# A change to a kernel

A Trainium2 kernel in raw Bass. Each change is traced through the code before it is run; then its result is given, and at the end why.

## The inputs

From the reference program:

~~~python
kernel_name = 'mk_recurrent_d2_jaxref_r4_41cfc6'
~~~

The reference program's inputs, by name, type and shape:

~~~text
L0_attn_x: float32 [4, 1024, 256]
L0_attn_qkv_w: float32 [256, 768]
L0_attn_qkv_b: float32 [768]
L0_attn_proj_w: float32 [256, 256]
L0_attn_proj_b: float32 [256]
L0_attn_rel_bias: float32 [127, 16]
L0_ffn_w_router: float32 [256, 32]
L0_ffn_w_gate: float32 [32, 256, 256]
L0_ffn_w_up: float32 [32, 256, 256]
L0_ffn_w_down: float32 [32, 256, 256]
L1_attn_Wq: float32 [256, 256]
L1_attn_bq: float32 [256]
L1_attn_Wk: float32 [256, 256]
L1_attn_bk: float32 [256]
L1_attn_Wv: float32 [256, 256]
L1_attn_bv: float32 [256]
L1_ffn_Wg: float32 [256, 8]
L1_ffn_bg: float32 [8]
L1_ffn_W1: float32 [8, 256, 1024]
L1_ffn_b1: float32 [8, 1024]
L1_ffn_W2: float32 [8, 1024, 256]
L1_ffn_b2: float32 [8, 256]
~~~

## The kernel

This version passes the check below. Parts that the changes do not touch are left out, as marked.

~~~python
import numpy as np
import concourse.bass as bass
from concourse import mybir
F32 = mybir.dt.float32
I32 = mybir.dt.int32
BF16 = mybir.dt.bfloat16
ALU = mybir.AluOpType
ACT = mybir.ActivationFunctionType
AX = mybir.AxisListType
P = 128
BATCH, SEQ, D = 4, 1024, 256
T = BATCH * SEQ
NT = T // P
KD = D // P
LN_EPS = 1e-5
HEADS, WIN = 16, 64
HD = D // HEADS
PAIRS = HEADS // 2
E0, F0 = 32, 256
CAP = -(-5 * T // (4 * E0))
SLOTS0 = E0 * CAP
E1, F1, TOPK = 8, 1024, 2
PAIR_SLOTS, SINGLE_SLOTS, PAIRS_BEFORE = T * TOPK // (2 * P), E1, 18
MIXED = range(PAIRS_BEFORE, PAIRS_BEFORE + SINGLE_SLOTS)
SLOT_TILES = [2] * PAIRS_BEFORE + [1, 2] * SINGLE_SLOTS + [2] * (PAIR_SLOTS - MIXED.stop)
SLOT_AT = [*range(0, 2 * MIXED.start, 2), *[at for n in MIXED for at in (2 * PAIR_SLOTS + n - MIXED.start, 2 * n)],
           *range(2 * MIXED.stop, 2 * PAIR_SLOTS, 2)]
NSLOT = len(SLOT_TILES)
# ... lines 29 to 32 left out
UNIT_EPS, TOPK_EPS = 1e-8, 1e-8
CONST_COLS = {}
def constants():
    p = np.arange(P)
    parts = [
# ... lines 38 to 42 left out
        ("iota0", np.tile(np.arange(E0), (P, 1))),
        ("iota0_low", np.tile(np.arange(E0) - E0, (P, 1))),
        ("iota1_low", np.tile(np.arange(E1) - E1, (P, 1))),
        ("token", (np.arange(NT) * P)[None, :] + p[:, None] + 1),
        ("tile_no", np.tile(np.arange(NT) + 1, (P, 1))),
        ("row_no", np.tile(np.arange(P), (P, 1))),
        ("row_aside", 3 * T + 3 * (P + 1) - 2 + np.arange(TILES1)[None, :] % 2 * P + p[:, None]),
        ("slot_start", np.tile(np.array(SLOT_AT) * P, (P, 1))),
    ]
    at = 0
# ... lines 53 to 55 left out
    const = np.concatenate([a for _, a in parts], 1).astype(np.float32)
# ... lines 57 to 59 left out
    dft = np.concatenate([np.cos(ang), -np.sin(ang), alt[:, None], np.tile(alt[:, None], (1, P))], 1)
# ... lines 61 to 66 left out
CONSTS = constants()
class Waits:
    def __init__(self, engine):
        self.engine, self.seen = engine, {}
    def wait_ge(self, sem, value):
        if self.seen.get(sem, 0) < value:
            self.engine.wait_ge(sem, value)
            self.seen[sem] = value
class Count:
    def __init__(self):
        self.n = 0
    def step(self):
        self.n += 1
        return 1
class Use:
    def __init__(self, bank, before, filled, emptied):
        self.bank, self.before, self.filled, self.emptied = bank, before, filled, emptied
class Banks:
    def __init__(self):
        self.fills, self.frees, self.use = [0] * 8, [0] * 8, {}
    def take(self, item, bank, frees=1):
        before = self.frees[bank]
        self.fills[bank] += 1
        self.frees[bank] += frees
        self.use[item] = Use(bank, before, self.fills[bank], self.frees[bank])
GT = 4 * CAP // P
GROUP = 4
UNITS, UW, UT, SR, PR0, STEPS = NT // 2, 4, 2 * P, 2, 3, 2 * NT
FIRST_TILES = 7
RR, TILES0, ROWS_AT_ONCE = 4, SLOTS0 // P, 8
FIRST_EXPERT_STEP = 8
POOL_STEPS = [*range(9), *range(50, STEPS)]
QUARTERS = NT // 4
BY_ACT = 16
def schedule0(banks):
    plan, turns = [], {"misc": 0, "gu": 0}
    def bank_of(kind):
        turns[kind] += 1
        return {"misc": (2, 3), "gu": (4, 5)}[kind][turns[kind] % 2]
    def add(what, *at):
        item = (what, *at)
        plan.append(item)
        if what in ("q", "v", "pturn", "oturn", "proj", "rows", "down"):
            banks.take(item, bank_of("misc"))
        elif what == "k":
            banks.take(item, bank_of("misc"), 2)
        elif what == "gu":
            banks.take(item, bank_of("gu"))
        elif what == "score":
            banks.take(item, at[0] % 2)
        elif what == "pv":
            banks.take((*item, 0), 6)
            banks.take((*item, 1), 7)
        elif what == "turn":
            layer, g = at
            for t in range(g, g + 8, 2):
                banks.take(("turn", layer, t // 2), (4, 5)[(t // 2) % 2])
        elif what == "logits0" and at[0] in (8, 24):
            banks.take(("logits0", at[0] // 16), 6 + at[0] // 16)
        elif what == "route0_count":
            for i in range(2):
                banks.take(("before0", i), 4 + i)
                banks.take(("total0", i), 6 + i)
        elif what == "route0_sum":
            banks.take(item, 4)
        elif what == "fold":
            for c in range(KD):
                banks.take(("wf", at[0], c), 4 + c)
        elif what == "fold_bias":
            banks.take(item, 4)
        elif what == "route1":
            banks.take(item, 4)
    def routing():
        for n in range(2):
            turned(8 * (n + 2))
            yield
        add("fold", 0)
        yield
        for n, what in enumerate(("best", "hot", "count", "put", "rows")):
            if n < 2:
                add("fold", n + 1)
            add(f"route0_{what}")
            if n == 2:
                add("fold_bias")
            yield
        add("route0_sum")
        add("route0_known")
        yield
        for what in ("get", "gate"):
            add(f"route0_{what}")
            yield
    def experts():
        add("load0_first")
        for n in range(RR):
            add("load_rows0", n)
        yield
        for n in range(GT):
            add("rows", n)
            if n % 2:
                yield
        for ex in range(E0):
            grp, j = divmod(ex, GROUP)
            add("gu", ex, 0)
            if grp + 1 < E0 // GROUP:
                for t in ((0,), (1,), (2,), (3, 4))[j]:
                    add("rows", (grp + 1) * GT + t)
            yield
            if ex:
                add("down", ex - 1)
                if 1 < ex + 1 < E0:
                    add("load_down", ex + 1)
                yield
            add("gu", ex, 1)
            if ex + 2 < E0:
                add("load_gu", ex + 2)
            yield
        add("down", E0 - 1)
        yield
    projected, to_route = set(), []
    def combination():
        add("x_again")
        for q in range(QUARTERS + 2):
            if q >= 2:
                while 4 * (q - 2) + 3 not in projected:
                    yield
                add("mix_add", q - 2)
            if q < QUARTERS:
                add("mix_gather", q)
                if q == 0:
                    yield
            if 1 <= q <= QUARTERS:
                add("mix_gate", q - 1)
            if q >= 2 and q % 2:
                g = 4 * (q - 3)
                yield
                add("stats", 1, g)
                yield
                add("norm", 1, g)
                yield
                add("turn", 1, g)
                to_route.append(g)
            elif to_route:
                add("route1", to_route.pop())
            yield
        add("route1", to_route.pop())
    def advance(generator, n=1):
        return [next(generator, generator) for _ in range(n)][-1] is generator
    route, ffn, combine = routing(), experts(), combination()
    def turned(g):
        add("turn", 0, g)
        add("logits0", g)
    add("stats", 0, 0)
    add("norm", 0, 0)
    add("stats", 0, 8)
# ... lines 221 to 224 left out
    for what in "qkv":
        add(what, 0)
    add("norm", 0, 16)
    add("logits0", 0)
    for s in range(2):
        add("score", s)
    add("stats", 0, 24)
    add("norm", 0, 24)
    turned(8)
    for s in range(STEPS + 5):
        u, g = divmod(s, UW)
        if s + 2 < STEPS:
# ... lines 237 to 254 left out
CH = 2 * P
CHUNKS, PER_BATCH = T // CH, SEQ // CH
QQ, KK, VV = 0, 1, 2
HR, FIRST_H_BANK = 3, 2
WR = 3
XR = 4
YR = 6
ROW_PARTS = range(4), range(4, 2 * NT // ROWS_AT_ONCE)
ROW_GROUPS = [(k, t) for t in range(0, NT, ROWS_AT_ONCE) for k in range(TOPK)]
DX = D + 2 * E1
XS_AT = PAIRS_BEFORE
IN_ORDER = NSLOT - 6
PASS_AT_ONCE = 2
FR, SR1, PR1 = 5, 2, 3
NO_ROW = 2 * T
def schedule1(banks):
    plan, turns = [], {"spectra": 0}
    def add(what, *at):
        item = (what, *at)
        plan.append(item)
        if what == "spectra":
            for n in (KK, VV, QQ):
                turns["spectra"] += 1
                banks.take(("spectra", at[0], n), turns["spectra"] % 2)
        elif what == "nyq_count":
            banks.take(("nyq_upto",), 2)
            banks.take(("nyq_total",), 3)
        elif what == "route1_count":
            banks.take(("before1",), 4)
            banks.take(("total1",), 5)
        elif what == "nyq_turn":
            banks.take(item, 6)
        elif what == "inverse" or item == ("rows_of", 0):
            banks.take(item, 7)
        elif what == "xg_turn":
            banks.take(item, 6)
        elif what == "w1":
            if at[0] == 0:
                for c in range(HR):
                    banks.take((*item, c), FIRST_H_BANK + c)
        elif what == "w2":
            banks.take(item, 5)
# ... lines 297 to 321 left out
    def passes(n):
        return range(QUARTERS)[PASS_AT_ONCE * (n - IN_ORDER):][:PASS_AT_ONCE] if n >= IN_ORDER else ()
# ... lines 324 to 363 left out
def build(nc, a, out):
    top, SBUF_END = [16512], 229344
    def place(name, shape, dtype=F32):
        size = 2 if dtype == BF16 else 4
        for n in shape[1:]:
            size *= n
        t = nc.alloc_sbuf_tensor_at(name, list(shape), dtype, offset=top[0])
        top[0] += -(-size // 32) * 32
        assert top[0] <= SBUF_END, (name, top[0])
        return t
    def dram(name, shape):
        return nc.dram_tensor(name, shape, F32, kind="Internal").ap()
    signal = nc.alloc_semaphore
    PS = nc.alloc_psum_tensor("PS", [P, 8, 512], F32)
    banks = Banks()
    plan0 = schedule0(banks)
    plan1 = schedule1(banks)
    use = banks.use
    full = [signal(f"bank{b}_full") for b in range(8)]
    free = [signal(f"bank{b}_free") for b in range(8)]
# ... lines 384 to 394 left out
    const = place("const", [P, CONSTS[0].shape[1]])
    C = {n: const[:, lo:hi] for n, (lo, hi) in CONST_COLS.items()}
# ... lines 397 to 404 left out
    stats = place("stats", [P, NT, 6])
# ... lines 406 to 408 left out
    NB = D + 1
    RN = E1 + 3
# ... lines 411 to 417 left out
    X = place("X", [P, NT, D])
    xn_base = top[0]
    XN = place("XN", [P, NT, D])
    after_xn = top[0]
    XT = place("XT", [P, NT // 2, KD, 2 * P])
    s_base = top[0]
    S = place("S", [P, NT, D])
# ... lines 425 to 434 left out
    first0 = place("first0", [P, NT])
# ... lines 436 to 439 left out
    logit0 = place("logit0", [P, NT, E0])
    tmp0 = place("tmp0", [P, NT, E0])
    hot0 = place("hot0", [P, NT, E0])
    totals0 = place("totals0", [P, E0, NT])
    running0 = place("running0", [P, E0, NT])
    reset0 = place("reset0", [P, E0, NT])
# ... lines 446 to 452 left out
    KB = place("KB", [P, KD, UW, 4, WIN])
    VW = 2 * HD + 1
    VB = place("VB", [P, 2, 2, PAIRS, 2, VW])
# ... lines 456 to 459 left out
    PT = place("PT", [P, 2, KD, 4, P])
    after_pt = top[0]
    inv_sum = place("inv_sum", [P, KD, 4, 2])
    O = place("O", [P, 2, PAIRS, HD])
    OT = place("OT", [P, 2, P])
# ... lines 465 to 476 left out
    best0 = place("best0", [P, NT])
# ... lines 478 to 490 left out
    prob1 = place("prob1", [P, NT, E1])
    tmp1 = place("tmp1", [P, NT, E1])
    hot1 = place("hot1", [P, TOPK, NT, E1])
    both1 = place("both1", [P, NT, E1])
    totals1 = place("totals1", [P, E1, NT])
    running1 = place("running1", [P, E1, NT])
    reset1 = place("reset1", [P, E1, NT])
    best1 = place("best1", [P, TOPK, NT])
# ... lines 499 to 543 left out
    Z = place("Z", [P, 3, 3, 2, CH])
    SQ = place("SQ", [P, 2, 3, 2, CH])
    MAG = place("MAG", [P, 3, 3, CH])
    PR = place("PR", [P, 2, 4, CH])
    RUN = place("RUN", [P, 2, 2, CH])
    U = place("U", [P, 2, 2, CH])
    s1 = place("s1", [P, 2, 2, D])
    KF = KF1
    top[0] = persistent_top
    WE = place("WE", [P, WR, WEXP])
# ... lines 554 to 581 left out
    const_in = signal("const_in")
# ... lines 583 to 591 left out
    hot0_ready, put_ready, get_ready = signal("hot0_ready"), signal("put_ready"), signal("get_ready")
    rows0_cut, hot_tile0_found, hot_tile0_ready = signal("rows0_cut"), signal("hot_tile0_found"), signal("hot_tile0_ready")
    hot_row0_ready, row0_step, rows0_known = signal("hot_row0_ready"), signal("row0_step"), signal("rows0_known")
# ... lines 595 to 609 left out
    def wait_xn(w, layer, t):
        if layer == 0 and t < BY_ACT:
            w.wait_ge(ln_xn_act, t + 1)
        else:
            w.wait_ge(ln_xn, NT * layer - BY_ACT + t + 1)
    def wait_xn0(w):
        wait_xn(w, 0, BY_ACT - 1)
        wait_xn(w, 0, NT - 1)
    def wait_fold(w):
        u = use["fold_bias",]
        w.wait_ge(full[u.bank], u.filled)
    def wait_layer0_end(w):
        u = use["proj", NT - 1]
        w.wait_ge(free[u.bank], u.emptied)
        for i in range(2):
            w.wait_ge(y0_out[i], 16 * E0)
# ... lines 626 to 650 left out
    def wait_x_free(w):
        w.wait_ge(x1_saved, 16 * QUARTERS)
        w.wait_ge(xn_saved, 16 * (NT // 8))
        last = use["turn", 1, NT // 2 - 1]
        w.wait_ge(full[last.bank], last.filled)
    def wait_rows_known(w):
        w.wait_ge(rows_ready, 3)
        w.wait_ge(weights_saved, 16)
        w.wait_ge(chosen_ready, 1)
    def wait_attn1_end(w):
        for i in range(2):
            w.wait_ge(s1_saved[i], 16 * (CHUNKS // 2))
        w.wait_ge(ran, 2 * CHUNKS)
        w.wait_ge(summed, 2 * CHUNKS)
    def wait_sums(w, n):
        w.wait_ge(y1_out, 16 * sum(SLOT_TILES[:n + 1]))
    def tensor(e):
        w = Waits(e)
        def fill_from(u):
            w.wait_ge(free[u.bank], u.before)
        def emptied(item):
            w.wait_ge(free[use[item].bank], use[item].emptied)
        def turn(layer, g):
            w.wait_ge(const_in, 16)
            for pair in range(g // 2, g // 2 + 4):
                u = use["turn", layer, pair]
                fill_from(u)
                out_v = PS[:, u.bank, :].rearrange("p (k n) -> p k n", k=KD)
                for k in range(KD):
                    for j in range(2):
                        wait_xn(w, layer, 2 * pair + j)
                        m = e.transpose(out_v[:, k, j * P:(j + 1) * P], XN[:, 2 * pair + j, k * P:(k + 1) * P], ident)
                m.then_inc(full[u.bank], 1)
        def fold(n):
            w.wait_ge(wn_in[n], 16)
            w.wait_ge(dft_in, 48)
            for c in range(KD):
                u = use["wf", n, c]
                fill_from(u)
                for k in range(KD):
                    m = e.matmul(PS[:, u.bank, 0:NB], Wn[:, n, k, c * P:(c + 1) * P], dft[:, k, 0:NB], start=k == 0,
                                 stop=k == KD - 1)
                m.then_inc(full[u.bank], 1)
        def fold_bias():
            u = use["fold_bias",]
            fill_from(u)
            for part, at in enumerate((0, P, NB)):
                for k in range(KD):
                    m = e.matmul(PS[:, u.bank, 3 * part:3 * part + 3], dft[:, k, at:at + P], bn[:, :, k], start=k == 0,
                                 stop=k == KD - 1)
            m.then_inc(full[u.bank], 1)
        for what, *at in plan0:
            if what == "turn":
                turn(*at)
            elif what == "logits0":
                g, = at
                w.wait_ge(router0_in, 16)
                for t in range(g, g + 8):
                    emptied(("turn", 0, t // 2))
                    if t % 16 == 0:
                        fill_from(use["logits0", t // 16])
                    for k in range(KD):
                        m = e.matmul(PS[:, 6 + t // 16, t % 16 * E0:(t % 16 + 1) * E0],
                                     XT[:, t // 2, k, t % 2 * P:(t % 2 + 1) * P], router0[:, k, :], start=k == 0,
                                     stop=k == KD - 1)
                if g % 16:
                    m.then_inc(full[6 + g // 16], 1)
            elif what == "route0_count":
                flat = hot0[:, :, :].rearrange("p t e -> p (t e)")
                w.wait_ge(hot0_ready, 1)
                for i in range(2):
                    for kind, of in (("before0", "before"), ("total0", "ones")):
                        u = use[kind, i]
                        fill_from(u)
                        e.matmul(PS[:, u.bank, :], C[of], flat[:, 512 * i:512 * (i + 1)], start=True,
                                 stop=True).then_inc(full[u.bank], 1)
            elif what == "route0_sum":
                u = use["route0_sum",]
                fill_from(u)
                w.wait_ge(hot_row0_ready, NT // ROWS_AT_ONCE)
                w.wait_ge(hot_tile0_ready, NT // ROWS_AT_ONCE)
                for t in range(NT):
                    m = e.matmul(PS[:, u.bank, 0:TILES0], hot_row0[:, t, :], hot_tile0[:, t, :], start=t == 0, stop=t == NT - 1)
                m.then_inc(full[u.bank], 1)
            elif what in ("q", "k"):
                unit, = at
                u = use[what, unit]
# ... lines 738 to 954 left out
    def vector(e):
        w = Waits(e)
        step, nyq_n, inv_n, bind_n = Count(), Count(), Count(), Count()
        def filled_by(u):
            w.wait_ge(full[u.bank], u.filled)
        def stats_of(layer, g):
            for t in range(g, g + 8):
                if layer == 0:
                    w.wait_ge(x_in[t // 4], 16)
                else:
                    w.wait_ge(x1_ready, t // 4 + 1)
                e.bn_stats(stats[:, t, :], X[:, t, :]).then_inc(ln_stat, 1)
                w.wait_ge(ln_stat, NT * layer + t + 1)
                m = e.bn_aggr(mean_var[:, t, :], stats[:, t, :])
            m.then_inc(ln_aggr, 1)
            nth = (NT * layer + g) // 8 + 1
            w.wait_ge(ln_aggr, nth)
            e.tensor_scalar(rstd[:, g:g + 8], mean_var[:, g:g + 8, 1], LN_EPS, None, ALU.add).then_inc(ln_var, 1)
        def normalize(layer, g):
            nth = (NT * layer + g) // 8 + 1
            w.wait_ge(ln_root, nth)
            e.reciprocal(rstd[:, g:g + 8], rstd[:, g:g + 8]).then_inc(ln_rstd, 1)
            w.wait_ge(ln_rstd, nth)
            if layer == 0 and g < BY_ACT:
                e.scalar_tensor_tensor(out=shift0[:, g:g + 8], in0=mean_var[:, g:g + 8, 0], scalar=-1.0,
                                       in1=rstd[:, g:g + 8], op0=ALU.mult, op1=ALU.mult).then_inc(ln_shift, 1)
                return
            if layer:
                wait_xn0(w)
            for t in range(g, g + 8):
                e.tensor_scalar(XN[:, t, :], X[:, t, :], mean_var[:, t, 0:1], rstd[:, t:t + 1], ALU.subtract,
                                ALU.mult).then_inc(ln_xn, 1)
        def over_experts(v, n_e):
            return v.unsqueeze(2).to_broadcast([P, NT, n_e])
        def over_tiles(v, n_e):
            return v.unsqueeze(1).to_broadcast([P, NT, n_e])
        def routed():
            w.wait_ge(route, step.n)
        def first_best(scores, best, iota_low, n_e, tmp, hot, first):
            routed()
            e.tensor_tensor(tmp, scores, over_experts(best, n_e), ALU.is_equal).then_inc(route, step.step())
            routed()
            e.scalar_tensor_tensor(out=tmp, in0=tmp, scalar=-float(n_e), in1=over_tiles(iota_low, n_e), op0=ALU.mult,
                                   op1=ALU.add).then_inc(route, step.step())
            routed()
            e.tensor_reduce(first, tmp, AX.X, ALU.min).then_inc(route, step.step())
            routed()
            e.tensor_scalar(first, first, float(n_e), None, ALU.add).then_inc(route, step.step())
            routed()
            return e.tensor_tensor(hot, over_tiles(iota_low, n_e), over_experts(first, n_e), ALU.is_equal)
        def make_reset(reset):
            e.memset(reset, 1.0).then_inc(route, step.step())
            routed()
            e.memset(reset[:, :, 0:1], 0.0).then_inc(reset_ready, 1)
        def count_before(before, totals_use, n_e, reset, nth, totals, running, pos):
            tot_te = totals.rearrange("p e t -> p t e")
            run_te = running.rearrange("p e t -> p t e")
            per = min(512 // n_e, NT)
            for i, u in enumerate(totals_use):
                filled_by(u)
                src = PS[:, u.bank, 0:per * n_e].rearrange("p (t e) -> p t e", e=n_e)
                e.tensor_copy(tot_te[:, i * per:(i + 1) * per, :], src).then_inc(free[u.bank], 1)
            for u in totals_use:
                w.wait_ge(free[u.bank], u.emptied)
            w.wait_ge(reset_ready, nth)
            flat = [v.rearrange("p e t -> p (e t)") for v in (running, reset, totals)]
            e.tensor_tensor_scan(flat[0], flat[1], flat[2], 0.0, ALU.mult, ALU.add).then_inc(route, step.step())
            routed()
            e.tensor_tensor(flat[0], flat[0], flat[2], ALU.subtract).then_inc(route, step.step())
            routed()
            for i, u in enumerate(before):
                filled_by(u)
                src = PS[:, u.bank, 0:per * n_e].rearrange("p (t e) -> p t e", e=n_e)
                e.tensor_tensor(pos[:, i * per:(i + 1) * per, :], src, run_te[:, i * per:(i + 1) * per, :],
                                ALU.add).then_inc(free[u.bank], 1)
            for u in before:
                w.wait_ge(free[u.bank], u.emptied)
        for what, *at in plan0:
            if what == "stats":
                stats_of(*at)
            elif what == "norm":
                normalize(*at)
            elif what == "route0_best":
                make_reset(reset0[:, :, :])
                for i in range(2):
                    u = use["logits0", i]
                    filled_by(u)
                    e.tensor_copy(logit0[:, 16 * i:16 * (i + 1), :],
                                  PS[:, u.bank, :].rearrange("p (t e) -> p t e", e=E0)).then_inc(free[u.bank], 1)
                for i in range(2):
                    w.wait_ge(free[6 + i], use["logits0", i].emptied)
                wait_xn0(w)
                e.tensor_reduce(best0[:, :], logit0[:, :, :], AX.X, ALU.max).then_inc(route, step.step())
            elif what == "route0_hot":
                first_best(logit0[:, :, :], best0[:, :], C["iota0_low"], E0, tmp0[:, :, :], hot0[:, :, :],
                           first0[:, :]).then_inc(hot0_ready, 1)
            elif what == "route0_count":
                count_before([use["before0", i] for i in range(2)], [use["total0", i] for i in range(2)], E0,
                             reset0[:, :, :], 1, totals0[:, :, :], running0[:, :, :], tmp0[:, :, :])
            elif what == "route0_put":
                w.wait_ge(hot0_ready, 1)
                e.tensor_tensor(tmp0[:, :, :], tmp0[:, :, :], hot0[:, :, :], ALU.mult).then_inc(route, step.step())
                routed()
                e.tensor_reduce(pos0[:, :], tmp0[:, :, :], AX.X, ALU.add).then_inc(route, step.step())
                routed()
                e.tensor_scalar(taken0[:, :], pos0[:, :], float(CAP), None, ALU.is_lt).then_inc(route, step.step())
                routed()
                e.scalar_tensor_tensor(out=pos0[:, :], in0=first0[:, :], scalar=float(CAP), in1=pos0[:, :],
# ... lines 1063 to 1080 left out
                                       op0=ALU.mult, op1=ALU.add).then_inc(rows0_cut, 1)
            elif what == "route0_rows":
                w.wait_ge(rows0_cut, 1)
                for t in range(0, NT, ROWS_AT_ONCE):
                    some = slice(t, t + ROWS_AT_ONCE)
                    e.tensor_tensor(hot_tile0[:, some, :],
                                    C["row_no"][:, 0:TILES0].unsqueeze(1).to_broadcast([P, ROWS_AT_ONCE, TILES0]),
                                    tile0_f[:, some].unsqueeze(2).to_broadcast([P, ROWS_AT_ONCE, TILES0]),
                                    ALU.is_equal).then_inc(hot_tile0_found, 1)
                    e.tensor_tensor(hot_row0[:, some, :],
                                    C["row_no"].unsqueeze(1).to_broadcast([P, ROWS_AT_ONCE, P]),
                                    in_tile0[:, some].unsqueeze(2).to_broadcast([P, ROWS_AT_ONCE, P]),
                                    ALU.is_equal).then_inc(hot_row0_ready, 1)
            elif what == "route0_known":
                u = use["route0_sum",]
                filled_by(u)
                e.tensor_scalar(row0_v[:, :], PS[:, u.bank, 0:TILES0], 1.0, None, ALU.subtract).then_inc(free[u.bank], 1)
                w.wait_ge(free[u.bank], u.emptied)
# ... lines 1099 to 1101 left out
            elif what == "route0_get":
                w.wait_ge(put_ready, 1)
                e.tensor_scalar(pos0[:, :], pos0[:, :], float(SLOTS0 - 1), None, ALU.min).then_inc(route, step.step())
                routed()
                e.tensor_copy(slot_get[:, :], pos0[:, :]).then_inc(get_ready, 1)
                w.wait_ge(hot0_ready, 1)
                e.tensor_tensor(logit0[:, :, :], logit0[:, :, :], over_experts(best0[:, :], E0),
                                ALU.subtract).then_inc(centered0, 1)
            elif what == "route0_gate":
                w.wait_ge(exp0_ready, 1)
                e.tensor_reduce(gate_eff[:, :], logit0[:, :, :], AX.X, ALU.add).then_inc(route, step.step())
                routed()
                e.reciprocal(gate_eff[:, :], gate_eff[:, :]).then_inc(route, step.step())
                routed()
                e.tensor_tensor(gate_eff[:, :], gate_eff[:, :], taken0[:, :], ALU.mult).then_inc(gate_ready, 1)
            elif what == "q_bias":
                w.wait_ge(attn_in, 96)
                w.wait_ge(const_in, 16)
                for half in range(2):
                    m = e.tensor_scalar(q_bias[:, half, :], qkv_b[:, 0:KD], C["head_scale"][:, half:half + 1], None,
# ... lines 1122 to 1244 left out
        def nyq_done():
            w.wait_ge(nyq_step, nyq_n.n)
        def inv_done():
            w.wait_ge(inv_step, inv_n.n)
        for what, *at in plan1:
# ... lines 1250 to 1280 left out
            elif what == "route1_choose":
                w.wait_ge(exp1_ready, 1)
                e.tensor_reduce(sum1[:, :], prob1[:, :, :], AX.X, ALU.add).then_inc(route, step.step())
                routed()
                e.reciprocal(sum1[:, :], sum1[:, :]).then_inc(route, step.step())
                routed()
                e.tensor_tensor(prob1[:, :, :], prob1[:, :, :], over_experts(sum1[:, :], E1), ALU.mult).then_inc(
                    route, step.step())
                for k in range(TOPK):
                    routed()
                    e.tensor_reduce(best1[:, k, :], prob1[:, :, :], AX.X, ALU.max).then_inc(route, step.step())
                    first_best(prob1[:, :, :], best1[:, k, :], C["iota1_low"], E1, tmp1[:, :, :], hot1[:, k, :, :],
                               first1[:, :]).then_inc(route, step.step())
                    routed()
                    if k == 0:
                        e.scalar_tensor_tensor(out=prob1[:, :, :], in0=hot1[:, k, :, :], scalar=-2.0, in1=prob1[:, :, :],
                                               op0=ALU.mult, op1=ALU.add).then_inc(route, step.step())
                e.tensor_tensor(both1[:, :, :], hot1[:, 0, :, :], hot1[:, 1, :, :], ALU.add).then_inc(hot1_ready, 1)
            elif what == "nyq_running":
                u = use["nyq_total",]
# ... lines 1301 to 1314 left out
                e.tensor_tensor(nyq_scan[:, :], nyq_scan[:, :], nyq[:, QQ, :], ALU.mult).then_inc(nyq_scanned, 1)
            elif what == "route1_count":
                make_reset(reset1[:, :, :])
                count_before([use["before1",]], [use["total1",]], E1, reset1[:, :, :], 2, totals1[:, :, :],
                             running1[:, :, :], tmp1[:, :, :])
            elif what == "route1_slots":
                whole, part = rows_f[:, 0, :], rows_f[:, 1, :]
                e.tensor_tensor(count_f[:, :], running1[:, :, NT - 1], totals1[:, :, NT - 1], ALU.add).then_inc(
                    route, step.step())
                routed()
# ... lines 1325 to 1349 left out
                e.tensor_tensor(rows_base[:, 1, :], rows_base[:, 1, :], rows_end[:, 0, :], ALU.subtract).then_inc(
                    route, step.step())
                e.tensor_tensor(later1[:, :, :], tmp1[:, :, :], over_tiles(whole, E1), ALU.is_ge).then_inc(
                    route, step.step())
                routed()
                e.tensor_tensor(later1[:, :, :], later1[:, :, :], over_tiles(rows_base[:, 1, :], E1), ALU.mult).then_inc(
                    route, step.step())
                e.tensor_tensor(both1[:, :, :], tmp1[:, :, :], over_tiles(rows_base[:, 0, :], E1), ALU.add).then_inc(
                    route, step.step())
                routed()
                e.tensor_tensor(both1[:, :, :], both1[:, :, :], later1[:, :, :], ALU.add).then_inc(route, step.step())
                for k in range(TOPK):
                    routed()
                    e.tensor_tensor(tmp1[:, :, :], both1[:, :, :], hot1[:, k, :, :], ALU.mult).then_inc(route, step.step())
                    routed()
                    e.tensor_reduce(slot_f[:, k, :], tmp1[:, :, :], AX.X, ALU.add).then_inc(route, step.step())
                routed()
                e.tensor_copy(slot1[:, :, :], slot_f[:, :, :]).then_inc(slot1_ready, 1)
# ... lines 1368 to 1592 left out
        def filled_by(u):
            w.wait_ge(full[u.bank], u.filled)
# ... lines 1595 to 1807 left out
    def gpsimd(e):
        w = Waits(e)
        def load_rows0(n):
            w.wait_ge(rows0_known, 1)
            w.wait_ge(xn0_saved, 16 * (NT // 8))
            wait_xn0(w)
            if n >= RR:
                u = use["rows", n - RR]
                w.wait_ge(full[u.bank], u.filled)
            e.indirect_dma_start(
                out=rows0[:, n % RR, :], out_offset=None, in_=xn0_dram,
                in_offset=bass.IndirectOffsetOnAxis(ap=token0_of[:, n:n + 1], axis=0), bounds_check=T - 1,
                oob_is_err=False).then_inc(rows_in[n % RR], 16)
# ... lines 1821 to 1831 left out
        for what, *at in plan0:
            if what == "route0_rows":
                w.wait_ge(const_in, 16)
                for i in range(NT // ROWS_AT_ONCE):
                    w.wait_ge(hot_tile0_found, i + 1)
                    numbers = C["token"][:, i * ROWS_AT_ONCE:(i + 1) * ROWS_AT_ONCE]
                    some = slice(i * ROWS_AT_ONCE, (i + 1) * ROWS_AT_ONCE)
                    e.tensor_tensor(hot_tile0[:, some, :], hot_tile0[:, some, :],
                                    numbers.unsqueeze(2).to_broadcast([P, ROWS_AT_ONCE, TILES0]), ALU.mult).then_inc(
                        hot_tile0_ready, 1)
            elif what == "load_rows0":
# ... lines 1843 to 1855 left out
            elif what == "down":
                ex, = at
                i, u, first = ex % 2, use["down", ex], ex * CAP
                w.wait_ge(y0_copied, ex + 1)
                e.dma_start(result0[first:first + P, :], y0[:, i, 0, :]).then_inc(y0_out[i], 16)
                w.wait_ge(free[u.bank], u.emptied)
                e.dma_start(result0[first + P:first + CAP, :], y0[0:CAP - P, i, 1, :]).then_inc(y0_out[i], 16)
            elif what == "mix_gather":
                q, = at
                w.wait_ge(get_ready, 1)
                for i in range(2):
                    w.wait_ge(y0_out[i], 16 * E0)
                if q >= 2:
                    w.wait_ge(x1_ready, q - 1)
                for j in range(4):
                    t = 4 * q + j
                    e.indirect_dma_start(
                        out=got0[:, q % 2, j, :], out_offset=None, in_=result0,
                        in_offset=bass.IndirectOffsetOnAxis(ap=slot_get[:, t:t + 1], axis=0), bounds_check=SLOTS0 - 1,
                        oob_is_err=False).then_inc(got_in[q % 2], 16)
        w.wait_ge(const_in, 16)
        wait_layer0_end(w)
        e.tensor_copy(row_small[:, :], C["row_no"]).then_inc(row_small_ready, 1)
        for what, *at in plan1:
# ... lines 1880 to 1957 left out
            elif what == "last":
                for i in range(FR):
                    w.wait_ge(stored[i], 16 * sum(t for n, t in enumerate(SLOT_TILES) if IN_ORDER <= n and n % FR == i))
    def sync(e):
        w = Waits(e)
        def load_gate_up(ex):
            if ex >= 2:
                u = use["gu", ex - 2, 1]
                w.wait_ge(full[u.bank], u.filled)
            for n, name in enumerate(("w_gate", "w_up")):
                e.dma_start(wgt0[:, ex % 2, n, :, :], a[name][ex].rearrange("(k p) n -> p k n", p=P)).then_inc(gu_in[ex % 2], 16)
        def load_down(ex):
            if ex >= 2:
                u = use["down", ex - 2]
                w.wait_ge(full[u.bank], u.filled)
            e.dma_start(wgt0[:, ex % 2, 2, :, :], a["w_down"][ex].rearrange("(k p) n -> p k n", p=P)).then_inc(dn_in[ex % 2], 16)
        e.dma_start(const[:, :], a["const"]).then_inc(const_in, 16)
        for q in range(QUARTERS):
            e.dma_start(X[:, 4 * q:4 * q + 4, :], x_view[:, 4 * q:4 * q + 4, :]).then_inc(x_in[q], 16)
            if q == 3:
                e.dma_start(qkv_w[:, :, :], a["qkv_w"].rearrange("(k p) n -> p k n", p=P)).then_inc(qkv_w_in, 16)
        e.dma_start(qkv_b[:, :], a["qkv_b"]).then_inc(attn_in, 16)
        e.dma_start(v_bias[:, 0, :], a["v_b"].partition_broadcast(P)).then_inc(attn_in, 16)
# ... lines 1981 to 1988 left out
        for what, *at in plan0:
# ... lines 1990 to 2002 left out
            elif what == "x_again":
                for i in range(2):
                    w.wait_ge(y0_out[i], 16 * E0)
                for q in range(QUARTERS):
                    e.dma_start(X[:, 4 * q:4 * q + 4, :], x_view[:, 4 * q:4 * q + 4, :]).then_inc(x_in[q], 16)
# ... lines 2008 to 2020 left out
            elif what == "mix_add":
                q, = at
                w.wait_ge(x1_ready, q + 1)
                e.dma_start(x1_view[:, 4 * q:4 * q + 4, :], X[:, 4 * q:4 * q + 4, :]).then_inc(x1_saved, 16)
        def load_xs(q, half):
            e.dma_start(xs[q][:, half, :, :], xs_view[:, half, 4 * q:4 * q + 4, :]).then_inc(x_in[q], 16)
        for what, *at in plan1:
# ... lines 2028 to 2083 left out
def kernel(**inputs):
# ... lines 2085 to 2087 left out
    const, dft, inv = CONSTS
# ... lines 2089 to 2110 left out
    for name, v in data.items():
        arrays[f"in_{name}"] = np.ascontiguousarray(v)
        a[name] = nc.dram_tensor(f"in_{name}", v.shape, mybir.dt.from_np(v.dtype), kind="ExternalInput").ap()
    out = nc.dram_tensor("out", (T, D), F32, kind="ExternalOutput").ap()
# ... lines 2115 to 2118 left out
~~~

## The check

Each version is built for the chip and then run in the instruction-level simulator with its race detector on. The run must end, and the outputs must be finite and agree with the reference within bounds. A version can fail by a data race, a semaphore race, a deadlock, NaN or inf, wrong values, a read of memory that it has not written, or a refusal by the build. The simulator fills memory that was never written with NaN and refuses most reads of bytes that still belong to an earlier tile.

## Change 1, to the kernel above

~~~diff
--- before.py
+++ after.py
@@ -94,8 +94,8 @@
 UNITS, UW, UT, SR, PR0, STEPS = NT // 2, 4, 2 * P, 2, 3, 2 * NT
 FIRST_TILES = 7
 RR, TILES0, ROWS_AT_ONCE = 4, SLOTS0 // P, 8
-FIRST_EXPERT_STEP = 8
-POOL_STEPS = [*range(9), *range(50, STEPS)]
+FIRST_EXPERT_STEP = 15
+POOL_STEPS = [*range(16), *range(50, STEPS)]
 QUARTERS = NT // 4
 BY_ACT = 16
 def schedule0(banks):
@@ -121,13 +121,13 @@
             layer, g = at
             for t in range(g, g + 8, 2):
                 banks.take(("turn", layer, t // 2), (4, 5)[(t // 2) % 2])
-        elif what == "logits0" and at[0] in (8, 24):
-            banks.take(("logits0", at[0] // 16), 6 + at[0] // 16)
+        elif what == "logits0":
+            banks.take(item, 4 + at[0] // 8 % 2)
         elif what == "route0_count":
             for i in range(2):
                 banks.take(("before0", i), 4 + i)
                 banks.take(("total0", i), 6 + i)
-        elif what == "route0_sum":
+        elif item == ("route0_sum", 0):
             banks.take(item, 4)
         elif what == "fold":
             for c in range(KD):
@@ -137,19 +137,38 @@
         elif what == "route1":
             banks.take(item, 4)
     def routing():
-        for n in range(2):
-            turned(8 * (n + 2))
+        add("logits0", 8)
+        yield
+        add("logits0_out", 8)
+        add("turn", 0, 16)
+        yield
+        add("logits0", 16)
+        yield
+        add("logits0_out", 16)
+        add("turn", 0, 24)
+        yield
+        add("logits0", 24)
+        yield
+        add("fold", 0)
+        add("logits0_out", 24)
+        add("route0_best")
+        yield
+        add("fold", 1)
+        add("route0_match")
+        yield
+        add("fold", 2)
+        add("route0_hot")
+        yield
+        add("fold_bias")
+        add("route0_count")
+        yield
+        for what in ("running", "pos", "put"):
+            add(f"route0_{what}")
             yield
-        add("fold", 0)
-        yield
-        for n, what in enumerate(("best", "hot", "count", "put", "rows")):
-            if n < 2:
-                add("fold", n + 1)
-            add(f"route0_{what}")
-            if n == 2:
-                add("fold_bias")
+        for half in range(2):
+            add("route0_rows", half)
             yield
-        add("route0_sum")
+            add("route0_sum", half)
         add("route0_known")
         yield
         for what in ("get", "gate"):
@@ -212,9 +231,6 @@
     def advance(generator, n=1):
         return [next(generator, generator) for _ in range(n)][-1] is generator
     route, ffn, combine = routing(), experts(), combination()
-    def turned(g):
-        add("turn", 0, g)
-        add("logits0", g)
     add("stats", 0, 0)
     add("norm", 0, 0)
     add("stats", 0, 8)
@@ -226,11 +242,12 @@
         add(what, 0)
     add("norm", 0, 16)
     add("logits0", 0)
+    add("logits0_out", 0)
+    add("turn", 0, 8)
+    add("stats", 0, 24)
+    add("norm", 0, 24)
     for s in range(2):
         add("score", s)
-    add("stats", 0, 24)
-    add("norm", 0, 24)
-    turned(8)
     for s in range(STEPS + 5):
         u, g = divmod(s, UW)
         if s + 2 < STEPS:
@@ -704,17 +721,16 @@
                 turn(*at)
             elif what == "logits0":
                 g, = at
+                u = use["logits0", g]
                 w.wait_ge(router0_in, 16)
+                fill_from(u)
                 for t in range(g, g + 8):
                     emptied(("turn", 0, t // 2))
-                    if t % 16 == 0:
-                        fill_from(use["logits0", t // 16])
                     for k in range(KD):
-                        m = e.matmul(PS[:, 6 + t // 16, t % 16 * E0:(t % 16 + 1) * E0],
+                        m = e.matmul(PS[:, u.bank, t % 8 * E0:(t % 8 + 1) * E0],
                                      XT[:, t // 2, k, t % 2 * P:(t % 2 + 1) * P], router0[:, k, :], start=k == 0,
                                      stop=k == KD - 1)
-                if g % 16:
-                    m.then_inc(full[6 + g // 16], 1)
+                m.then_inc(full[u.bank], 1)
             elif what == "route0_count":
                 flat = hot0[:, :, :].rearrange("p t e -> p (t e)")
                 w.wait_ge(hot0_ready, 1)
@@ -725,13 +741,16 @@
                         e.matmul(PS[:, u.bank, :], C[of], flat[:, 512 * i:512 * (i + 1)], start=True,
                                  stop=True).then_inc(full[u.bank], 1)
             elif what == "route0_sum":
-                u = use["route0_sum",]
-                fill_from(u)
-                w.wait_ge(hot_row0_ready, NT // ROWS_AT_ONCE)
-                w.wait_ge(hot_tile0_ready, NT // ROWS_AT_ONCE)
-                for t in range(NT):
+                half, = at
+                u = use["route0_sum", 0]
+                if half == 0:
+                    fill_from(u)
+                w.wait_ge(hot_row0_ready, (half + 1) * NT // 2 // ROWS_AT_ONCE)
+                w.wait_ge(hot_tile0_ready, (half + 1) * NT // 2 // ROWS_AT_ONCE)
+                for t in range(half * NT // 2, (half + 1) * NT // 2):
                     m = e.matmul(PS[:, u.bank, 0:TILES0], hot_row0[:, t, :], hot_tile0[:, t, :], start=t == 0, stop=t == NT - 1)
-                m.then_inc(full[u.bank], 1)
+                if half:
+                    m.then_inc(full[u.bank], 1)
             elif what in ("q", "k"):
                 unit, = at
                 u = use[what, unit]
@@ -990,12 +1009,13 @@
             return v.unsqueeze(1).to_broadcast([P, NT, n_e])
         def routed():
             w.wait_ge(route, step.n)
-        def first_best(scores, best, iota_low, n_e, tmp, hot, first):
+        def match_best(scores, best, iota_low, n_e, tmp):
             routed()
             e.tensor_tensor(tmp, scores, over_experts(best, n_e), ALU.is_equal).then_inc(route, step.step())
             routed()
             e.scalar_tensor_tensor(out=tmp, in0=tmp, scalar=-float(n_e), in1=over_tiles(iota_low, n_e), op0=ALU.mult,
                                    op1=ALU.add).then_inc(route, step.step())
+        def first_best(iota_low, n_e, tmp, hot, first):
             routed()
             e.tensor_reduce(first, tmp, AX.X, ALU.min).then_inc(route, step.step())
             routed()
@@ -1006,14 +1026,16 @@
             e.memset(reset, 1.0).then_inc(route, step.step())
             routed()
             e.memset(reset[:, :, 0:1], 0.0).then_inc(reset_ready, 1)
+        def take_totals(totals_use, n_e, totals):
+            tot_te = totals.rearrange("p e t -> p t e")
+            per = min(512 // n_e, NT)
+            for i, u in enumerate(totals_use):
+                filled_by(u)
+                src = PS[:, u.bank, 0:per * n_e].rearrange("p (t e) -> p t e", e=n_e)
+                e.tensor_copy(tot_te[:, i * per:(i + 1) * per, :], src).then_inc(free[u.bank], 1)
         def count_before(before, totals_use, n_e, reset, nth, totals, running, pos):
-            tot_te = totals.rearrange("p e t -> p t e")
             run_te = running.rearrange("p e t -> p t e")
             per = min(512 // n_e, NT)
-            for i, u in enumerate(totals_use):
-                filled_by(u)
-                src = PS[:, u.bank, 0:per * n_e].rearrange("p (t e) -> p t e", e=n_e)
-                e.tensor_copy(tot_te[:, i * per:(i + 1) * per, :], src).then_inc(free[u.bank], 1)
             for u in totals_use:
                 w.wait_ge(free[u.bank], u.emptied)
             w.wait_ge(reset_ready, nth)
@@ -1034,28 +1056,35 @@
                 stats_of(*at)
             elif what == "norm":
                 normalize(*at)
+            elif what == "logits0_out":
+                g, = at
+                u = use["logits0", g]
+                filled_by(u)
+                e.tensor_copy(logit0[:, g:g + 8, :], PS[:, u.bank, 0:8 * E0].rearrange("p (t e) -> p t e", e=E0)).then_inc(
+                    free[u.bank], 1)
+                if g == 0:
+                    make_reset(reset0[:, :, :])
             elif what == "route0_best":
-                make_reset(reset0[:, :, :])
-                for i in range(2):
-                    u = use["logits0", i]
-                    filled_by(u)
-                    e.tensor_copy(logit0[:, 16 * i:16 * (i + 1), :],
-                                  PS[:, u.bank, :].rearrange("p (t e) -> p t e", e=E0)).then_inc(free[u.bank], 1)
-                for i in range(2):
-                    w.wait_ge(free[6 + i], use["logits0", i].emptied)
+                for g in range(0, NT, 8):
+                    u = use["logits0", g]
+                    w.wait_ge(free[u.bank], u.emptied)
                 wait_xn0(w)
                 e.tensor_reduce(best0[:, :], logit0[:, :, :], AX.X, ALU.max).then_inc(route, step.step())
+            elif what == "route0_match":
+                match_best(logit0[:, :, :], best0[:, :], C["iota0_low"], E0, tmp0[:, :, :])
             elif what == "route0_hot":
-                first_best(logit0[:, :, :], best0[:, :], C["iota0_low"], E0, tmp0[:, :, :], hot0[:, :, :],
-                           first0[:, :]).then_inc(hot0_ready, 1)
+                first_best(C["iota0_low"], E0, tmp0[:, :, :], hot0[:, :, :], first0[:, :]).then_inc(hot0_ready, 1)
             elif what == "route0_count":
+                take_totals([use["total0", i] for i in range(2)], E0, totals0[:, :, :])
+            elif what == "route0_running":
                 count_before([use["before0", i] for i in range(2)], [use["total0", i] for i in range(2)], E0,
                              reset0[:, :, :], 1, totals0[:, :, :], running0[:, :, :], tmp0[:, :, :])
-            elif what == "route0_put":
+            elif what == "route0_pos":
                 w.wait_ge(hot0_ready, 1)
                 e.tensor_tensor(tmp0[:, :, :], tmp0[:, :, :], hot0[:, :, :], ALU.mult).then_inc(route, step.step())
                 routed()
                 e.tensor_reduce(pos0[:, :], tmp0[:, :, :], AX.X, ALU.add).then_inc(route, step.step())
+            elif what == "route0_put":
                 routed()
                 e.tensor_scalar(taken0[:, :], pos0[:, :], float(CAP), None, ALU.is_lt).then_inc(route, step.step())
                 routed()
@@ -1081,7 +1110,7 @@
                                        op0=ALU.mult, op1=ALU.add).then_inc(rows0_cut, 1)
             elif what == "route0_rows":
                 w.wait_ge(rows0_cut, 1)
-                for t in range(0, NT, ROWS_AT_ONCE):
+                for t in range(at[0] * NT // 2, (at[0] + 1) * NT // 2, ROWS_AT_ONCE):
                     some = slice(t, t + ROWS_AT_ONCE)
                     e.tensor_tensor(hot_tile0[:, some, :],
                                     C["row_no"][:, 0:TILES0].unsqueeze(1).to_broadcast([P, ROWS_AT_ONCE, TILES0]),
@@ -1092,7 +1121,7 @@
                                     in_tile0[:, some].unsqueeze(2).to_broadcast([P, ROWS_AT_ONCE, P]),
                                     ALU.is_equal).then_inc(hot_row0_ready, 1)
             elif what == "route0_known":
-                u = use["route0_sum",]
+                u = use["route0_sum", 0]
                 filled_by(u)
                 e.tensor_scalar(row0_v[:, :], PS[:, u.bank, 0:TILES0], 1.0, None, ALU.subtract).then_inc(free[u.bank], 1)
                 w.wait_ge(free[u.bank], u.emptied)
@@ -1289,7 +1318,8 @@
                 for k in range(TOPK):
                     routed()
                     e.tensor_reduce(best1[:, k, :], prob1[:, :, :], AX.X, ALU.max).then_inc(route, step.step())
-                    first_best(prob1[:, :, :], best1[:, k, :], C["iota1_low"], E1, tmp1[:, :, :], hot1[:, k, :, :],
+                    match_best(prob1[:, :, :], best1[:, k, :], C["iota1_low"], E1, tmp1[:, :, :])
+                    first_best(C["iota1_low"], E1, tmp1[:, :, :], hot1[:, k, :, :],
                                first1[:, :]).then_inc(route, step.step())
                     routed()
                     if k == 0:
@@ -1315,6 +1345,7 @@
                 e.tensor_tensor(nyq_scan[:, :], nyq_scan[:, :], nyq[:, QQ, :], ALU.mult).then_inc(nyq_scanned, 1)
             elif what == "route1_count":
                 make_reset(reset1[:, :, :])
+                take_totals([use["total1",]], E1, totals1[:, :, :])
                 count_before([use["before1",]], [use["total1",]], E1, reset1[:, :, :], 2, totals1[:, :, :],
                              running1[:, :, :], tmp1[:, :, :])
             elif what == "route1_slots":
@@ -1832,7 +1863,7 @@
         for what, *at in plan0:
             if what == "route0_rows":
                 w.wait_ge(const_in, 16)
-                for i in range(NT // ROWS_AT_ONCE):
+                for i in range(at[0] * NT // 2 // ROWS_AT_ONCE, (at[0] + 1) * NT // 2 // ROWS_AT_ONCE):
                     w.wait_ge(hot_tile0_found, i + 1)
                     numbers = C["token"][:, i * ROWS_AT_ONCE:(i + 1) * ROWS_AT_ONCE]
                     some = slice(i * ROWS_AT_ONCE, (i + 1) * ROWS_AT_ONCE)
@@ -1971,9 +2002,10 @@
                 u = use["down", ex - 2]
                 w.wait_ge(full[u.bank], u.filled)
             e.dma_start(wgt0[:, ex % 2, 2, :, :], a["w_down"][ex].rearrange("(k p) n -> p k n", p=P)).then_inc(dn_in[ex % 2], 16)
-        e.dma_start(const[:, :], a["const"]).then_inc(const_in, 16)
         for q in range(QUARTERS):
             e.dma_start(X[:, 4 * q:4 * q + 4, :], x_view[:, 4 * q:4 * q + 4, :]).then_inc(x_in[q], 16)
+            if q == 1:
+                e.dma_start(const[:, :], a["const"]).then_inc(const_in, 16)
             if q == 3:
                 e.dma_start(qkv_w[:, :, :], a["qkv_w"].rearrange("(k p) n -> p k n", p=P)).then_inc(qkv_w_in, 16)
         e.dma_start(qkv_b[:, :], a["qkv_b"]).then_inc(attn_in, 16)
~~~

### Trace

1. Hunks in order.
- `FIRST_EXPERT_STEP` 8 to 15; `POOL_STEPS` starts with `range(16)`.
- `banks.take` for `logits0`: banks 6/7 in two uses become bank `4 + at[0] // 8 % 2` in four uses. `route0_sum` takes bank 4 for half 0 only.
- `routing()`: more, smaller pieces, with new items `logits0_out`, `route0_match`, `route0_running`, `route0_pos`; `rows` and `sum` get a half index.
- Prologue: `turned` is gone; `logits0_out` 0 and turn 8 come right after `logits0` 0; stats/norm 24 move before the scores.
- Tensor: `logits0` writes 256 columns of one bank and signals per group; `route0_sum` runs in two halves.
- Vector: `first_best` and `count_before` are split; `logits0_out` copies per group; `make_reset(reset0)` moves to group 0.
- Pool: the row loop is halved.
- Sync: the `const` load follows X quarter 1.

2. Bank history of 4 and 5 at the start. Turn (0,0) fills pairs 0..3 into 4,5,4,5. `logits0` 0 takes bank 4 and the tensor engine does `fill_from(u)` plus `emptied(("turn", 0, t // 2))` for pairs 0..3. Turn (0,8) next fills bank 4, so it needs the free from `logits0_out` 0, which precedes it in the plan. Group 8 takes bank 5, 16 takes bank 4, 24 takes bank 5. Groups 8 and 16 are each followed by `logits0_out` before the next turn. Every fill waits for the exact free count left by the previous user, so one bank never has two open users, and increments of `free[4]` from different engines are serialized by the fills between them.

3. Inside a group, eight tiles with 32 columns each start with `start=k == 0`. The Trainium skill (PSUM) says a first matmul clears status bits over the bank, not data. Each tile's k=0, k=1 pair is finished before the next tile begins, so a cleared bit of a finished tile is harmless. Columns `t % 8 * E0` run 0 to 255; the copy reads `0:8 * E0`. Widths match, and `logit0[:, g:g + 8, :]` covers 0..31 over g = 0, 8, 16, 24.

4. Does `route0_best` read all of `logit0` completed? It waits `free[u.bank] >= u.emptied` for all four uses. Those increments sit on the copies themselves. The removed waits on `free[6 + i]` are thus replaced. `wait_xn0` remains before the write of `best0`.

5. Fold 0 stands before `logits0_out` 24 in the plan. On the tensor engine, fold 0 with c=1 takes bank 5, whose previous user is `logits0` 24; it waits for the vector copy. Could that cycle? Only if the vector engine evacuates fold 0 before doing `logits0_out` 24. The engine that empties `wf` is in omitted lines. If that is ScalarE, the vector engine reaches the copy without depending on fold 0. The printed vector branches contain no fold item, but its list is partly omitted, so this remains the main open point. The tensor engine itself only stalls.

6. Folds 1 and 2 and `fold_bias` follow. `fold_bias` now comes before `route0_count`, so bank 4 goes fold 2, bias, `before0` 0. The plan records the takes in that order and the tensor loop executes the same order. `route0_count` on the tensor engine waits `hot0_ready`, incremented by vector's earlier `route0_hot`; no cycle in the printed lines.

7. Totals: `take_totals` copies banks 6 and 7 at `route0_count`; `count_before` at `route0_running` waits `free >= u.emptied` before scanning. A later `pv` in 6 or 7 can only raise that count after the totals are freed, so the wait cannot pass early. `before0` holds 4/5 one step longer; the next item there is `route0_sum`, three steps later, since the experts have not begun. `reset_ready` reaches 1 at group 0, well before it is waited on.

8. The split vector chain: `match_best` ends with an increment of `route`, and `first_best` begins with `routed()`. `route0_pos` ends with the reduce into `pos0`; `route0_put` begins with `routed()`. `count_before` still waits for the frees of its position writes before `tmp0` is multiplied. `route` at `make_reset`: step 1, waited as 1, then `best0` makes 2. In layer 1 the `take_totals` call precedes `count_before`, the old order.

9. Two halves of the sum. Half 0: `(0 + 1) * 32 // 2 // 8` = 2 for both semaphores, tiles 0..15. Half 1: 4, tiles 16..31. Vector half 0 produces t = 0, 8; half 1 produces 16, 24. Pool loops i = 0,1 then 2,3, waiting `hot_tile0_found` 1..4. Vector writes tiles 16..31 while the tensor engine reads 0..15: disjoint bytes. Pool completions stay in order, because each core takes its share of instruction N before N+1.

10. Is the accumulation in bank 4 broken between the halves? `start` is true at t=0 only, `full[4]` rises after t=31, and `route0_known` waits for it. A matmul with `start=True` that ran into bank 4 between the halves would clear bits. Between the two items lies one yield: attention uses banks 0/1, 2/3, 6/7. `gu` uses 4/5, but belongs to the experts. Yields put rows 0 at index 12, rows 1 at 13, sum 1 with known at 14, counting one advance per step from step 0. Experts begin at 15. The advance calls are omitted, but the constants fit: before, known was at index 8 and the experts at 8.

11. Pool order: `load_rows0` waits `rows0_known`, set after both pool halves; the experts come after those in the plan. Later start leaves 54 loop steps for about 99 expert yields; the drain is omitted.

12. Early writes: `logit0` and `reset0` are now written before norm 24. An alias with X would be harmful. Their `place` calls come after that of S, and the `best0` wait on XN suggests X reuse there instead; the resets of `top` between are omitted. The old code already wrote `reset0` without `wait_xn0`.

13. `const` later: the tensor transposes wait `const_in`, vector's `q_bias` waits it, pool's row branch waits it. No printed first reader lacks a wait. Turn 16 and 24 at indices 1 and 3 precede units 8 and 12, which come near steps 32 and 48. The extra matmuls use fp32 operands as before.

14. Weighing: no fault follows from printed lines. Possible ones are a deadlock at fold 0 if vector empties it, and an alias in omitted placement. The riskiest new access is the sum split over bank 4; `FIRST_EXPERT_STEP = 15` with `start=t == 0` closes it. The forecast is a pass.

Verdict before the run: it passes the check (chance of passing: 80 in 100).

### Result

The version passed the check.

## Why change 1 passed

A near version deadlocked:

~~~text
DeadlockException: Deadlock detected!
simulate(): machine quiescent with 41 timeline(s) still parked — deadlock:
  core 0 I-10300: parked on SemWait { wait: SyncWait { sync_type: semaphore, id: 160, ant_name: Some("sc_max_done"), wait_mode: sem_ge_imm, wait_value: Some(1), wait_reg: None }, receive_overhead_ns: 35 }
  core 0 I-11534: parked on SemWait { wait: SyncWait { sync_type: semaphore, id: 139, ant_name: Some("ln_xn"), wait_mode: sem_ge_imm, wait_value: Some(16), wait_reg: None }, receive_overhead_ns: 0 }
[cut]
~~~

From that version to this one:

~~~diff
--- before.py
+++ after.py
@@ -139,5 +139,4 @@
     def routing():
         add("logits0", 8)
-        add("logits0_out", 0)
         yield
         add("logits0_out", 8)
@@ -244,4 +243,5 @@
     add("norm", 0, 16)
     add("logits0", 0)
+    add("logits0_out", 0)
     add("turn", 0, 8)
     add("stats", 0, 24)
~~~

The place where the near version breaks is bank 4 in the prologue. `("logits0", 0)` takes bank `4 + 0 // 8 % 2`, which is 4. The first pair of `("turn", 0, 8)` is pair 4, also bank 4, and the tensor engine's `fill_from(u)` waits for the free count that the copy in `logits0_out` 0 raises. This version plans `add("logits0_out", 0)` between the two, so the vector engine, following its list in order, makes that copy before `("norm", 0, 24)` and before any score work.

The near version put that item in `routing()`, after turn 8, norm 24 and the scores. The tensor engine then stops in turn 8, and `score` items behind it never issue. That matches the parked `sc_max_done` wait for 1. The parked `ln_xn` wait for 16 shows that norm 24 did not complete, since groups 16 and 24 give 8 increments each. Likely the ScalarE, held behind turn 8, never gave the root that norm 24 waits for; its lines are left out, and the printed message shows no bank wait.

The rule comes from the code: each engine walks one plan in order, so a bank's emptying item must precede, in the list of the engine that empties it, any work of that engine that depends, directly or through another engine, on the bank's next fill. The cycle lies in engine waits, so it would also hang a chip; not run there.

The trace in hindsight. The forecast was right. Step 2 decided it: it states that turn (0,8) needs the free from `logits0_out` 0 and that this item precedes it, which is the order the near version lacked. Step 7 is false in "three steps later": `route0_running` is at index 9 and `route0_sum` 0 at index 13, four steps; the bank order is unaffected. Step 13 is also false where it speaks of extra matmuls: `logits0` still runs 32 tiles of `KD` matmuls and `route0_sum` still runs 32, so the change moves matmuls and adds none. Step 14 named the split sum as the riskiest access, while the near run shows the prologue order was the fragile one. The doubts about fold 0 in step 5 and the aliasing in step 12 rested on left-out lines; the pass shows neither breaks this version in the simulator. Step 10's one advance per step and step 12's placement were also guesses from left-out lines.

To carry over. When a change moves a PSUM use to banks shared with other items of an ordered plan, check that the item emptying each use stands, in the list of the engine that does the emptying, before work of that engine that depends, directly or through another engine, on the bank's next fill.
